# A change to a kernel

A Trainium2 kernel in raw Bass. Each change is traced through the code before it is run; then its result is given, and at the end why.

## The inputs

From the reference program:

~~~python
kernel_name = 'mk_perceiver_d2_seqx_r4_3bd6bf'
~~~

The reference program's inputs, by name, type and shape:

~~~text
x: float32 [1, 128, 256]
ctx_1024: float32 [1, 12544, 256]
mask_BxS2_bk0: bool [1, 12544]
L0_xattn_Wq: float32 [256, 1024]
L0_xattn_Wkv: float32 [256, 2048]
L0_xattn_Wo: float32 [1024, 256]
L0_xattn_bo: float32 [256]
L0_attn_alpha: float32 []
L0_attn_Wq: float32 [256, 256]
L0_attn_bq: float32 [256]
L0_attn_Wk: float32 [256, 256]
L0_attn_bk: float32 [256]
L0_attn_Wv: float32 [256, 256]
L0_attn_bv: float32 [256]
L0_attn_W_o: float32 [16, 16, 16]
L0_attn_Wfc: float32 [256, 256]
L0_attn_bfc: float32 [256]
L0_ffn_Wg: float32 [256, 8]
L0_ffn_bg: float32 [8]
L0_ffn_W1: float32 [8, 256, 512]
L0_ffn_b1: float32 [8, 512]
L0_ffn_W2: float32 [8, 512, 256]
L0_ffn_b2: float32 [8, 256]
L1_xattn_W: float32 [256, 256]
L1_xattn_b: float32 [256]
L1_attn_W_xproj: float32 [256, 96]
L1_attn_W_dt: float32 [64, 256]
L1_attn_b_dt: float32 [256]
L1_attn_A_log: float32 [256, 16]
L1_attn_D: float32 [256]
L1_ffn_gate_w: float32 [32, 256]
L1_ffn_gate_bias: float32 [32]
L1_ffn_expert_gate: float32 [32, 128, 256]
L1_ffn_expert_up: float32 [32, 128, 256]
L1_ffn_expert_down: float32 [32, 256, 128]
L1_ffn_shared_gate: float32 [256, 256]
L1_ffn_shared_up: float32 [256, 256]
L1_ffn_shared_down: float32 [256, 256]
~~~

## The kernel

This version passes the check below. Parts that the changes do not touch are left out, as marked.

~~~python
from contextlib import ExitStack
import concourse.bass as bass
from concourse import mybir
F32 = mybir.dt.float32
F32R = mybir.dt.float32r
BF16 = mybir.dt.bfloat16
I32 = mybir.dt.int32
U8 = mybir.dt.uint8
ALU = mybir.AluOpType
ACT = mybir.ActivationFunctionType
AX_X = mybir.AxisListType.X
P = 128
D = 256
KT = D // P
EPS = 1e-5
BIG = 1e30
NT = 7
CK = NT * P
HK = CK // 2
H0, DH0 = 16, 64
H1, DH1 = 16, 16
HPT = P // DH1
E0, F0 = 8, 512
E1, F1 = 32, 128
NS1 = 2
# ... lines 26 to 32 stand in the diff
        ps = top.enter_context(nc.psum_tensor("ps", [P, 8, 512], F32))
        named = {}
        def sem(name):
            if name not in named:
                named[name] = top.enter_context(nc.semaphore(name))
            return named[name]
        count = {}
        def link(eng, ins, name):
            count[name] = count.get(name, 0) + 1
            ins.then_inc(sem(name), 1)
            eng.wait_ge(sem(name), count[name])
        v = {}
        def keep(name, shape, dt=F32):
            v[name] = sb(name, shape, dt)
            return v[name]
        res = keep("res", [P, D])
        xn = keep("xn", [P, D])
        xnT = keep("xnT", [P, KT, P])
        st6 = keep("st6", [P, 6])
        mv = keep("mv", [P, 2])
        vare = keep("vare", [P, 1])
        sd = keep("sd", [P, 1])
        rstd = keep("rstd", [P, 1])
        ident = keep("ident", [P, P])
        keep("ones", [P, P])
        keep("row0", [P, P])
        keep("tri", [P, P])
        keep("hmask", [P, HPT])
        keep("below", [P, E1, E1])
        keep("disti", [P, 2, P], I32)
        keep("dist", [P, P])
        keep("brow", [1, 3 * D])
        for name in ("aq", "ak", "av", "afc"):
            keep(name, [P, KT, D])
        keep("awo", [P, KT, DH1])
        keep("abqk", [P, 2 * KT])
        keep("alpha", [P, 1])
        keep("zero", [P, 1])
        keep("wg0", [P, KT, E0])
        keep("bg", [P, E0])
        keep("b2", [E0, D])
        keep("wx", [P, KT, D])
        keep("bx", [P, KT])
        keep("wxp", [P, KT, DTR + 2 * NST])
        keep("wdt", [DTR, D])
        keep("bdt", [1, D])
        keep("dskip", [P, D])
        keep("wr1", [P, KT, E1])
        keep("br1", [P, E1])
        def norm_vector(dve, n):
            if n > 0:
                dve.wait_ge(sem("res_ready"), n)
            link(dve, nc.vector.bn_stats(st6[:, :], res[:, :]), "norm_chain")
            link(dve, nc.vector.bn_aggr(mv[:, :], st6[:, :]), "norm_chain")
            nc.vector.tensor_scalar(vare[:, :], mv[:, 1:2], EPS, None, ALU.add).then_inc(sem("var_ready"), 1)
            dve.wait_ge(sem("sd_ready"), n + 1)
            link(dve, nc.vector.reciprocal(rstd[:, :], sd[:, :]), "norm_chain")
            nc.vector.tensor_scalar(xn[:, :], res[:, :], mv[:, 0:1], rstd[:, 0:1], ALU.subtract,
                                    ALU.mult).then_inc(sem("xn_ready"), 1)
            dve.wait_ge(sem("xn_turned"), n + 1)
            nc.vector.tensor_copy(xnT[:, :, :], ps[:, 7, 0:D].rearrange("p (k q) -> p k q", k=KT)).then_inc(
                sem("xnT_ready"), 1)
        def norm_scalar(act, n):
            act.wait_ge(sem("var_ready"), n + 1)
            nc.scalar.activation(sd[:, :], vare[:, :], ACT.Sqrt).then_inc(sem("sd_ready"), 1)
        def norm_tensor(pe, n):
            pe.wait_ge(sem("xn_ready"), n + 1)
            for k in range(KT):
                mm = nc.tensor.transpose(ps[:, 7, k * P:(k + 1) * P], xn[:, k * P:(k + 1) * P], ident[:, :])
            mm.then_inc(sem("xn_turned"), 1)
            pe.wait_ge(sem("xnT_ready"), n + 1)
        norms = (norm_vector, norm_scalar, norm_tensor)
        stage_context(nc, t, sb, sem, link, ps, norms, v)
        with ExitStack() as experts:
            v["wg"] = sb("wg", [P, KT, EA * F1], F32, experts)
            with ExitStack() as second:
                v["d_raw0"] = sb("d_raw0", [P, KT, CK], F32, second)
                for name, width in (("d_cTh", CK), ("d_cTl", CK), ("d_wxh", D), ("d_wxl", D)):
                    v[name] = sb(name, [P, KT, width], F32R, second)
                with ExitStack() as first:
                    v["w1"] = sb("w1", [P, KT, E0, F0], F32, first)
# ... lines 114 to 138 stand in the diff
def by_pair(x):
    return x[:, :, :].rearrange("p (m s) q -> p m s q", s=2)
def q_ps(ps):
    return ps[:, 0:2, :].rearrange("p b (m q) -> p (b m) q", q=P)
def stage_context(nc, t, sb, sem, link, ps, norms, v):
    norm_vector, norm_scalar, norm_tensor = norms
    res, xnT, ident, ones = v["res"], v["xnT"], v["ident"], v["ones"]
    chunks = t["ctxN"].shape[0]
    pairs = chunks // 2
    steps = H0 * 2
    last = pairs - 1
    PIECES = H0
    FIRST = 6
    SCALE = DH0 ** -0.5
    W = H0 * DH0
    with ExitStack() as keep:
        U = sb("U", [P, H0, D], F32, keep)
        den = sb("den", [P, H0], F32, keep)
        with ExitStack() as loop:
            flat = U[:, :, :].rearrange("p h d -> p (h d)")
            wq = flat[:, 0:KT * W].rearrange("p (k n) -> p k n", k=KT)
            wk = flat[:, KT * W:2 * KT * W].rearrange("p (k n) -> p k n", k=KT)
            qh = sb("qh", [P, H0, P], F32R, loop)
            ql = sb("ql", [P, H0, P], F32R, loop)
            K = sb("K", [P, H0, CK], F32R, loop)
            raw = sb("raw", [P, CK * KT], F32, loop)
            rawT = raw[:, :].rearrange("p (k n) -> p k n", k=KT)
            rawN = raw[:, :].rearrange("p (t d) -> p t d", t=NT)
            cTh = [sb(f"cTh{i}", [P, KT, CK], F32R, loop) for i in range(2)]
            cTl = [sb(f"cTl{i}", [P, KT, CK], F32R, loop) for i in range(2)]
            cNh = [sb(f"cNh{i}", [P, NT, D], F32R, loop) for i in range(2)]
            cNl = [sb(f"cNl{i}", [P, NT, D], F32R, loop) for i in range(2)]
            prob = sb("prob", [P, 2, HK], F32, loop)
            pTh = sb("pTh", [P, CK], F32R, loop)
            pTl = sb("pTl", [P, CK], F32R, loop)
            nm = sb("nm", [P, 2, H0], F32, loop)
            nmx = sb("nmx", [P, 1], F32, loop)
            al = sb("al", [P, 2], F32, loop)
            rs = sb("rs", [P, 2], F32, loop)
            rden = sb("rden", [P, H0], F32, loop)
            with ExitStack() as keys:
                wkh = sb("wkh", [P, KT, W], F32R, keys)
                wkl = sb("wkl", [P, KT, W], F32R, keys)
            wv = sb("wv", [P, KT, W], F32, loop)
            wo = sb("wo", [P, H0 // 2, D], F32, loop)
            UT = raw[:, 0:2 * D].rearrange("p (s k q) -> p s k q", s=2, k=KT)
            oT = raw[:, 2 * D:2 * D + H0 // 2 * P].rearrange("p (m q) -> p m q", q=P)
            S = [ps[:, 2 * i:2 * i + 2, 0:HK] for i in range(2)]
            pT_ps = ps[:, 4:6, :].rearrange("p b n -> p (b n)")[:, 0:CK]
            O = ps[:, 6, 0:D]
            halves = (slice(0, DH0), slice(DH0, P))
            def piece_bank(g, first):
                return 4 + g % 4 if first else 7
            def piece_of(g, s):
                return 2 * (g // 2) + s, slice((g % 2) * HK, (g % 2 + 1) * HK)
            with nc.Block() as block:
                @block.sync
                def _(sp):
                    sp.dma_start(res[:, :], t["x"]).then_inc(sem("x_in"), 16)
                    sp.dma_start(wq, t["wq0"]).then_inc(sem("wq_in"), 16)
                    sp.dma_start(rawT[:, :, :], t["ctxT"][0]).then_inc(sem("rawT_in"), 16)
                    sp.dma_start(wk, t["wk0"]).then_inc(sem("wk_in"), 16)
                    sp.wait_ge(sem("cT_ready"), 1)
                    sp.dma_start(rawN[:, :, :], t["ctxN"][0]).then_inc(sem("rawN_in"), 16)
                    with sp.Fori(1, chunks) as c:
                        sp.wait_ge(sem("cN_ready"), c)
                        sp.dma_start(rawT[:, :, :], t["ctxT"][bass.ds(c, 1)].rearrange("o p k n -> p (o k) n")).then_inc(sem("rawT_in"), 16)
                        sp.wait_ge(sem("cT_ready"), c + 1)
                        sp.dma_start(rawN[:, :, :], t["ctxN"][bass.ds(c, 1)].rearrange("o p k n -> p (o k) n")).then_inc(sem("rawN_in"), 16)
                    sp.wait_ge(sem("piece_done"), PIECES * chunks)
                    sp.dma_start(wv[:, :, :], t["wv0"]).then_inc(sem("post_in"), 16)
                    sp.dma_start(wo[:, :, :], t["wo0"]).then_inc(sem("post_in"), 16)
                @block.gpsimd
                def _(pool):
                    def nought(x):
                        return v["zero"][:, 0:1].unsqueeze(2).broadcast_to([P, x.shape[1], x.shape[2]])
                    def split(raw, hi, lo, ready, n):
                        nc.gpsimd.tensor_tensor(hi[:, :, :], raw[:, :, :], nought(raw), ALU.add).then_inc(sem("split_hi"), 1)
                        pool.wait_ge(sem("split_hi"), n)
                        nc.gpsimd.tensor_tensor(lo[:, :, :], raw[:, :, :], hi[:, :, :].bitcast(F32),
# ... lines 219 to 321 left out
                def _(dve):
# ... lines 323 to 399 left out
                    nc.vector.tensor_tensor(res[:, :], res[:, :], ps[:, 0, 0:D], ALU.add).then_inc(sem("res_ready"), 1)
# ... lines 401 to 469 left out
                                    pe.wait_ge(sem("pTl_ready"), i * steps + (u + 1))
                                for k in range(NT):
                                    mm = nc.tensor.matmul(O, p[:, k * P:(k + 1) * P], cn[:, k, :],
                                                          start=(n == 0), stop=(n == 3 * NT - 1))
                                    n += 1
                            mm.then_inc(sem("pv_done"), 1)
                            if not makes and g % 2 == 0 and g > 0:
                                turn(g // 2 - 1)
                    def turn(m):
                        if m == 0:
                            pe.wait_ge(sem("kl_ready"), PIECES * chunks)
                        else:
                            pe.wait_ge(sem("oT_ready"), m)
                        pe.wait_ge(sem("U_scaled"), m + 1)
                        for s in range(2):
                            for k in range(KT):
                                col = s * D + k * P
                                mm = nc.tensor.transpose(ps[:, 7, col:col + P], U[:, 2 * m + s, k * P:(k + 1) * P],
                                                         ident[:, :])
                        mm.then_inc(sem("U_turned"), 1)
                    def project(m):
                        if m == 0:
                            pe.wait_ge(sem("post_in"), 48)
                        pe.wait_ge(sem("UT_ready"), m + 1)
                        for s in range(2):
                            for k in range(KT):
                                mm = nc.tensor.matmul(ps[0:DH0, 7, s * P:(s + 1) * P],
                                                      wv[:, k, (2 * m + s) * DH0:(2 * m + s + 1) * DH0], UT[:, s, k, :],
                                                      start=(k == 0), stop=(k == KT - 1))
                        mm.then_inc(sem("projected"), 1)
                    with pe.Fori(0, last) as i:
                        round_of(i, False)
                    round_of(last, True)
                    pe.wait_ge(sem("consts_ready"), 1)
                    pe.wait_ge(sem("oT_ready"), H0 // 2 - 1)
                    nc.tensor.matmul(ps[:, 0, 0:D], ones[0:1, :], v["brow"][0:1, 0:D], start=True, stop=False)
                    for m in range(H0 // 2):
                        if m == H0 // 2 - 1:
                            turn(m)
                            project(m)
                            pe.wait_ge(sem("oT_ready"), m + 1)
                        mm = nc.tensor.matmul(ps[:, 0, 0:D], oT[:, m, :], wo[:, m, :], start=False,
                                              stop=(m == H0 // 2 - 1))
                    mm.then_inc(sem("y0_done"), 1)
def stage_mix1(nc, t, sb, sem, link, ps, norms, v):
    norm_vector, norm_scalar, norm_tensor = norms
    res, xnT, ident = v["res"], v["xnT"], v["ident"]
    wg, wu, wd, below = v["wg"], v["wu"], v["wd"], v["below"]
    FACTOR = 2.5
    EB = 4
    blocks = [range(e, min(e + EB, EA)) for e in range(0, EA, EB)]
    with ExitStack() as own:
        sc = sb("f_sc", [P, E1], F32, own)
        ch = sb("f_ch", [P, E1], F32, own)
        best = sb("f_best", [P, GR, 8], F32, own)
        gs = sb("f_gs", [P, GR], F32, own)
        gsel = sb("f_gsel", [P, GR], F32, own)
        grank = sb("f_grank", [P, GR], F32, own)
        gw = sb("f_gw", [P, GR, GR], F32, own)
        gt = sb("f_gt", [P, GR, GR], F32, own)
        top = sb("f_top", [P, TE], F32, own)
        over = sb("f_over", [P, E1], F32, own)
        same = sb("f_same", [P, E1], F32, own)
        PAD = E1 // 2
        run = [sb(f"f_run{i}", [P, PAD + E1], F32, own) for i in range(2)]
        sel = sb("f_sel", [P, E1], F32, own)
        one = sb("f_one", [P, 2], F32, own)
        comb = sb("f_comb", [P, EA], F32, own)
        gate = [sb(f"f_gate{i}", [P, EB * F1], F32, own) for i in range(2)]
        act_ = [sb(f"f_act{i}", [P, EB, P], F32, own) for i in range(2)]
        acc = [res[:, :], sb("f_acc", [P, D], F32, own)[:, :]]
        def y_of(n, j):
            return ps[:, 4 + 2 * (n % 2) + j // 2, (j % 2) * D:(j % 2 + 1) * D]
        with nc.Block() as block:
            @block.vector
            def _(dve):
                for i in range(2):
                    nc.vector.memset(run[i][:, 0:PAD], 0.0)
                norm_vector(dve, 5)
                def gated(n):
# ... lines 550 to 556 stand in the diff
                link(dve, nc.vector.tensor_scalar(sc[:, :], sc[:, :], 1.0, None, ALU.add), "mix1_chain")
                link(dve, nc.vector.reciprocal(sc[:, :], sc[:, :]), "mix1_chain")
                link(dve, nc.vector.tensor_tensor(ch[:, :], sc[:, :], v["br1"][:, :], ALU.add), "mix1_chain")
                for k in range(GR):
                    ins = nc.vector.max(best[:, k, :], ch[:, k * 8:(k + 1) * 8])
                link(dve, ins, "mix1_chain")
                link(dve, nc.vector.tensor_tensor(gs[:, :], best[:, :, 0], best[:, :, 1], ALU.add), "mix1_chain")
                rank_select(nc, dve, link, "mix1_chain", gs[:, :], GR, TG, gw[:, :, :], gt[:, :, :], grank[:, :],
                            gsel[:, :], below)
                link(dve, nc.vector.tensor_tensor(ch[:, :].rearrange("p (g e) -> p g e", g=GR),
                                                  ch[:, :].rearrange("p (g e) -> p g e", g=GR),
                                                  gsel[:, :].unsqueeze(2).broadcast_to([P, GR, E1 // GR]), ALU.mult), "mix1_chain")
                gated(0)
                link(dve, nc.vector.max(top[:, :], ch[:, :]), "mix1_chain")
                link(dve, nc.vector.tensor_scalar(run[0][:, PAD:], ch[:, :], top[:, TE - 1:TE], None, ALU.is_equal), "mix1_chain")
                link(dve, nc.vector.tensor_scalar(over[:, :], ch[:, :], top[:, TE - 1:TE], None, ALU.is_gt), "mix1_chain")
                nc.vector.tensor_reduce(one[:, 0:1], over[:, :], AX_X, ALU.add)
                nc.vector.tensor_copy(same[:, :], run[0][:, PAD:])
                a, shift = 0, 1
                while shift < E1:
                    link(dve, nc.vector.tensor_tensor(run[1 - a][:, PAD:], run[a][:, PAD:],
                                                      run[a][:, PAD - shift:PAD + E1 - shift], ALU.add), "mix1_chain")
                    a, shift = 1 - a, 2 * shift
                link(dve, nc.vector.tensor_scalar(sel[:, :], run[a][:, PAD:], one[:, 0:1], float(TE), ALU.add,
                                                  ALU.is_le), "mix1_chain")
                link(dve, nc.vector.tensor_tensor(sel[:, :], sel[:, :], same[:, :], ALU.mult), "mix1_chain")
                link(dve, nc.vector.tensor_tensor(sel[:, :], sel[:, :], over[:, :], ALU.add), "mix1_chain")
                gated(1)
                link(dve, nc.vector.tensor_tensor(sel[:, :], sel[:, :], sc[:, :], ALU.mult), "mix1_chain")
                link(dve, nc.vector.tensor_reduce(one[:, 0:1], sel[:, :], AX_X, ALU.add), "mix1_chain")
                link(dve, nc.vector.tensor_scalar(one[:, 0:1], one[:, 0:1], 1e-20, None, ALU.add), "mix1_chain")
                link(dve, nc.vector.reciprocal(one[:, 1:2], one[:, 0:1]), "mix1_chain")
                nc.vector.memset(comb[:, E1:EA], 1.0)
                nc.vector.tensor_scalar(comb[:, 0:E1], sel[:, :], one[:, 1:2], FACTOR, ALU.mult,
# ... lines 591 to 598 stand in the diff
                        else:
                            if e > 1:
                                dve.wait_ge(sem("y5_added"), e - 1)
# ... lines 602 to 610 stand in the diff
            def _(act):
                norm_scalar(act, 5)
                act.wait_ge(sem("logits1_done"), 1)
                nc.scalar.activation(sc[:, :], ps[:, 6, 0:E1], ACT.Exp, scale=-1.0).then_inc(sem("logits1_exp"), 1)
                def silu(n):
                    b, w = n % 2, len(blocks[n]) * F1
                    act.wait_ge(sem("gu_done"), n + 1)
                    if n >= 2:
                        act.wait_ge(sem("act_ready"), n - 1)
                    nc.scalar.activation(gate[b][:, 0:w], ps[:, b, 0:w], ACT.Silu).then_inc(sem("gate_ready"), 1)
                for n in range(len(blocks)):
                    silu(n)
            @block.tensor
            def _(pe):
                norm_tensor(pe, 5)
                for k in range(KT):
                    mm = nc.tensor.matmul(ps[:, 6, 0:E1], xnT[:, k, :], v["wr1"][:, k, :], start=(k == 0), stop=(k == KT - 1))
                mm.then_inc(sem("logits1_done"), 1)
                pe.wait_ge(sem("mix1_in"), 32)
                pe.wait_ge(sem("wd_in"), 16)
                def gate_up(n):
                    if n >= 2:
                        pe.wait_ge(sem("act_ready"), n - 1)
                    for bank, m in ((n % 2, wg), (2 + n % 2, wu)):
                        for j, e in enumerate(blocks[n]):
                            for k in range(KT):
                                mm = nc.tensor.matmul(ps[:, bank, j * P:(j + 1) * P], m[:, k, e * F1:(e + 1) * F1],
                                                      xnT[:, k, :], start=(k == 0), stop=(k == KT - 1))
                    mm.then_inc(sem("gu_done"), 1)
                def down(n):
                    pe.wait_ge(sem("act_ready"), n + 1)
# ... lines 642 to 649 stand in the diff
                    if n + 1 < len(blocks):
                        gate_up(n + 1)
                    down(n)
def stage_scan(nc, t, sb, sem, link, ps, norms, v):
    norm_vector, norm_scalar, norm_tensor = norms
    res, xn, xnT, ones, tri = v["res"], v["xn"], v["xnT"], v["ones"], v["tri"]
    LOG_EPS, CLAMP = -7.0, 20.0
    BD = 64
    NB = D // BD
    W = BD * NST
    with ExitStack() as own:
        ea = sb("e_ea", [P, D * NST], F32, own)
        dtT = sb("e_dtT", [DTR, P], F32, own)
        bc = sb("e_bc", [P, 2 * NST], F32, own)
        z = sb("e_z", [P, D], F32, own)
        pos = sb("e_pos", [P, D], F32, own)
        u = sb("e_u", [P, D], F32, own)
        s1 = sb("e_s", [P, D], F32, own)
        s2 = sb("e_s2", [P, D], F32, own)
        poly = sb("e_poly", [P, D], F32, own)
        delta = sb("e_delta", [P, D], F32, own)
        dx = sb("e_dx", [P, D], F32, own)
        y = sb("e_y", [P, D], F32, own)
        la = [sb(f"e_la{i}", [P, W], F32, own) for i in range(NB)]
        R = [sb(f"e_R{i}", [P, W], F32, own) for i in range(2)]
        inv = [sb(f"e_inv{i}", [P, W], F32, own) for i in range(2)]
        g = [sb(f"e_g{i}", [P, W], F32, own) for i in range(2)]
        def cn(x):
            return x.rearrange("p (c n) -> p c n", n=NST)
        def over_states(x):
            return x.unsqueeze(2).broadcast_to([P, BD, NST])
        def over_channels(x):
            return x.unsqueeze(1).broadcast_to([P, BD, NST])
        def bank2(n):
            return ps[:, n:n + 2, :].rearrange("p b n -> p (b n)")
        with nc.Block() as block:
            @block.sync
            def _(sp):
                sp.dma_start(ea[:, :], t["alog"].partition_broadcast(P)).then_inc(sem("alog_in"), 16)
                sp.dma_start(v["wu"][:, :, :], t["wu1"]).then_inc(sem("mix1_in"), 16)
                sp.dma_start(v["wd"][:, :, :], t["wd1"]).then_inc(sem("wd_in"), 16)
            @block.gpsimd
            def _(pool):
                def inputs(n):
                    b, cols = n % 2, slice(n * BD, (n + 1) * BD)
                    if n >= 2:
                        pool.wait_ge(sem("sum_done"), n - 1)
                    nc.gpsimd.tensor_tensor(cn(g[b][:, :]), over_states(dx[:, cols]), over_channels(bc[:, 0:NST]),
                                            ALU.mult).then_inc(sem("g_ready"), 1)
                pool.wait_ge(sem("dx_ready"), 1)
                pool.wait_ge(sem("bc_ready"), 1)
                inputs(0)
                pool.wait_ge(sem("ea_done"), 1)
                for n in range(2, NB):
                    nc.gpsimd.tensor_tensor(cn(la[n][:, :]), over_states(delta[:, n * BD:(n + 1) * BD]),
                                            cn(ea[:, n * W:(n + 1) * W]), ALU.mult).then_inc(sem("la_product"), 1)
                inputs(1)
                for n in range(NB):
                    b = n % 2
                    pool.wait_ge(sem("R_ready"), n + 1)
                    nc.gpsimd.tensor_tensor(cn(R[b][:, :]), cn(R[b][:, :]), over_channels(bc[:, NST:2 * NST]),
                                            ALU.mult).then_inc(sem("CR_ready"), 1)
                    if n + 2 < NB:
                        inputs(n + 2)
            @block.scalar
            def _(act):
                norm_scalar(act, 4)
                act.wait_ge(sem("absz_ready"), 1)
                nc.scalar.activation(u[:, :], u[:, :], ACT.Exp, scale=-1.0).then_inc(sem("u_ready"), 1)
                act.wait_ge(sem("alog_in"), 16)
                nc.scalar.activation(ea[:, :], ea[:, :], ACT.Exp).then_inc(sem("ea_done"), 1)
                for n in range(NB):
                    b = n % 2
                    act.wait_ge(sem("neg_ready"), n + 1)
                    nc.scalar.activation(inv[b][:, :], inv[b][:, :], ACT.Exp).then_inc(sem("inv_ready"), 1)
                    if n >= 2:
                        act.wait_ge(sem("y4_ready"), n - 1)
                    nc.scalar.activation(R[b][:, :], bank2(2 * b), ACT.Exp).then_inc(sem("R_ready"), 1)
            @block.vector
            def _(dve):
# ... lines 730 to 748 left out
                dve.wait_ge(sem("late_in"), 96)
                link(dve, nc.vector.tensor_tensor(y[:, :], xn[:, :], v["dskip"][:, :], ALU.mult), "scan_chain")
                link(dve, nc.vector.tensor_tensor(res[:, :], res[:, :], y[:, :], ALU.add), "scan_chain")
# ... lines 752 to 788 left out
                nc.vector.tensor_tensor(res[:, :], res[:, :], y[:, :], ALU.add).then_inc(sem("res_ready"), 1)
            @block.tensor
            def _(pe):
                norm_tensor(pe, 4)
                pe.wait_ge(sem("late_in"), 96)
# ... lines 794 to 827 left out
def stage_relu_context(nc, t, sb, sem, link, ps, norms, v):
    norm_vector, norm_scalar, norm_tensor = norms
    res, xnT, ident, wx, bx = v["res"], v["xnT"], v["ident"], v["wx"], v["bx"]
    chunks = t["ctxN"].shape[0]
    last = chunks // 2 - 1
    with ExitStack() as own:
# ... lines 834 to 856 left out
        S = ps[:, 2:4, 0:HK]
# ... lines 858 to 866 left out
        with nc.Block() as block:
# ... lines 868 to 905 left out
            def _(act):
# ... lines 907 to 912 left out
                act.wait_ge(sem("wx_in"), 32)
# ... lines 914 to 963 left out
            def _(dve):
# ... lines 965 to 1034 left out
                nc.vector.scalar_tensor_tensor(res[:, :], U[:, :], rden[:, 0:1], res[:, :], ALU.mult,
                                               ALU.add).then_inc(sem("res_ready"), 1)
            @block.tensor
            def _(pe):
# ... lines 1039 to 1066 left out
                for g in range(KG):
                    if g == 2:
                        norm_tensor(pe, 3)
                        pe.wait_ge(sem("wx_in"), 32)
# ... lines 1071 to 1140 left out
def stage_mix0(nc, t, sb, sem, link, ps, norms, v):
    norm_vector, norm_scalar, norm_tensor = norms
    res, xnT, ident = v["res"], v["xnT"], v["ident"]
    w1, w2, b1 = v["w1"], v["w2"], v["b1"]
    FT = F0 // P
    with ExitStack() as own:
        hT = [sb(f"c_hT{i}", [P, FT, P], F32, own) for i in range(2)]
        acc = [res[:, :], sb("c_acc", [P, D], F32, own)[:, :]]
# ... lines 1149 to 1157 left out
        with nc.Block() as block:
            @block.gpsimd
            def _(pool):
                pool.wait_ge(sem("wx_in"), 32)
# ... lines 1162 to 1171 left out
            def _(dve):
                norm_vector(dve, 2)
                dve.wait_ge(sem("logits0_done"), 1)
                dve.wait_ge(sem("router0_in"), 48)
# ... lines 1176 to 1187 left out
                def add(e):
                    dve.wait_ge(sem("y2_part"), e + 1)
                    y, w = ps[:, 4 + e % 2, 0:D], comb[:, e:e + 1]
                    if e == 1:
                        ins = nc.vector.tensor_scalar(acc[1], y, w, None, ALU.mult)
                    else:
                        if e > 1:
                            dve.wait_ge(sem("y2_added"), e - 1)
                        ins = nc.vector.scalar_tensor_tensor(acc[e % 2], y, w, acc[e % 2], ALU.mult, ALU.add)
                    ins.then_inc(sem("y2_added"), 1)
# ... lines 1198 to 1208 left out
                nc.vector.tensor_tensor(res[:, :], res[:, :], acc[1], ALU.add).then_inc(sem("res_ready"), 1)
            @block.scalar
            def _(act):
# ... lines 1212 to 1223 left out
                act.wait_ge(sem("b1_in"), 16)
# ... lines 1225 to 1228 left out
            def _(pe):
                norm_tensor(pe, 2)
                pe.wait_ge(sem("router0_in"), 48)
# ... lines 1232 to 1250 left out
                pe.wait_ge(sem("w1_in"), 16)
                hidden(0)
                hidden(1)
                pe.wait_ge(sem("w2_in"), 16)
# ... lines 1255 to 1263 left out
def stage_band(nc, t, sb, sem, link, ps, norms, v):
    norm_vector, norm_scalar, norm_tensor = norms
    res, xnT, ident, ones, row0, hmask, dist = (v[n] for n in ("res", "xnT", "ident", "ones", "row0", "hmask", "dist"))
    SCALE = DH1 ** -0.5
    MAX_W, MIN_W = 120.0, 24.0
    with ExitStack() as own:
# ... lines 1270 to 1292 left out
        with nc.Block() as block:
            @block.sync
            def _(sp):
                sp.dma_start(v["wg0"][:, :, :], t["wg0"]).then_inc(sem("router0_in"), 16)
                sp.dma_start(v["bg"][:, :], t["bg"].partition_broadcast(P)).then_inc(sem("router0_in"), 16)
                sp.dma_start(v["b2"][:, :], t["b2"]).then_inc(sem("router0_in"), 16)
                sp.dma_start(v["w1"][:, :, :, :], t["w1"]).then_inc(sem("w1_in"), 16)
                sp.dma_start(v["b1"][:, :], t["b1"]).then_inc(sem("b1_in"), 16)
                sp.dma_start(v["w2"][:, :, :], t["w2"]).then_inc(sem("w2_in"), 16)
                sp.dma_start(v["wx"][:, :, :], t["wx"]).then_inc(sem("wx_in"), 16)
                sp.dma_start(v["bx"][:, :], t["bx"]).then_inc(sem("wx_in"), 16)
                sp.dma_start(v["d_raw0"][:, :, :], t["ctxT"][0]).then_inc(sem("dctx_in0"), 16)
                sp.dma_start(v["wxp"][:, :, :], t["wxp"]).then_inc(sem("late_in"), 16)
                sp.dma_start(v["wdt"][:, :], t["wdt"]).then_inc(sem("late_in"), 16)
                sp.dma_start(v["bdt"][:, :], t["bdt"]).then_inc(sem("late_in"), 16)
                sp.dma_start(v["dskip"][:, :], t["dskip"].partition_broadcast(P)).then_inc(sem("late_in"), 16)
                sp.dma_start(v["wr1"][:, :, :], t["wr1"]).then_inc(sem("late_in"), 16)
                sp.dma_start(v["br1"][:, :], t["br1"].partition_broadcast(P)).then_inc(sem("late_in"), 16)
                sp.dma_start(v["wg"][:, :, :], t["wg1"]).then_inc(sem("mix1_in"), 16)
# ... lines 1312 to 1317 left out
            def _(dve):
# ... lines 1319 to 1380 left out
                nc.vector.tensor_tensor(res[:, :], res[:, :], ps[:, 1, 0:D], ALU.add).then_inc(sem("res_ready"), 1)
# ... lines 1382 to 1484 left out
def kernel(**inputs):
# ... lines 1486 to 1495 left out
    build(nc, t, out)
    r = _run(nc, [{f"in_{k}": a for k, a in arrays.items()}], core_ids=[0])
    return np.asarray(r.results[0]["out"]).reshape(1, P, D)
~~~

## The check

Each version is built for the chip and then run in the instruction-level simulator with its race detector on. The run must end, and the outputs must be finite and agree with the reference within bounds. A version can fail by a data race, a semaphore race, a deadlock, NaN or inf, wrong values, a read of memory that it has not written, or a refusal by the build. The simulator fills memory that was never written with NaN and refuses most reads of bytes that still belong to an earlier tile.

## Change 1, to the kernel above

~~~diff
--- before.py
+++ after.py
@@ -26,7 +26,7 @@
 EA = E1 + NS1
 GR, TG, TE = 4, 2, 8
 NST, DTR = 16, 64
-def build(nc, t, out, stop=9):
+def build(nc, t, out):
     with ExitStack() as top:
         def sb(name, shape, dt=F32, ctx=top):
             return ctx.enter_context(nc.sbuf_tensor(name, shape, dt))
@@ -114,25 +114,17 @@
                     v["w2"] = sb("w2", [P, E0 * F0 // P, D], F32, first)
                     v["b1"] = sb("b1", [P, E0 * F0 // P], F32, first)
                     stage_band(nc, t, sb, sem, link, ps, norms, v)
-                    if stop > 2:
-                        stage_mix0(nc, t, sb, sem, link, ps, norms, v)
-                if stop > 3:
-                    stage_relu_context(nc, t, sb, sem, link, ps, norms, v)
+                    stage_mix0(nc, t, sb, sem, link, ps, norms, v)
+                stage_relu_context(nc, t, sb, sem, link, ps, norms, v)
             v["wu"] = sb("wu", [P, KT, EA * F1], F32, experts)
             v["wd"] = sb("wd", [P, EA, D], F32, experts)
-            if stop > 4:
-                stage_scan(nc, t, sb, sem, link, ps, norms, v)
-            if stop > 5:
-                stage_mix1(nc, t, sb, sem, link, ps, norms, v)
-            finish(nc, sem, res, out, min(stop, 6))
+            stage_scan(nc, t, sb, sem, link, ps, norms, v)
+            stage_mix1(nc, t, sb, sem, link, ps, norms, v)
+            finish(nc, sem, res, out, 6)
 def finish(nc, sem, res, out, stages):
     with nc.Block() as block:
         @block.sync
         def _(sp):
-            if stages < 6:
-                for n, c in (("mix1_in", 32), ("w1_in", 16), ("w2_in", 16), ("b1_in", 16), ("router0_in", 48), ("late_in", 16 * 6), ("wx_in", 32), ("wd_in", 16 * (stages > 4))):
-                    if c:
-                        sp.wait_ge(sem(n), c)
             sp.wait_ge(sem("res_ready"), stages)
             sp.dma_start(out[:, :], res[:, :]).then_inc(sem("out_stored"), 16)
             sp.wait_ge(sem("out_stored"), 16)
@@ -550,7 +542,7 @@
                     b, w = n % 2, len(blocks[n]) * P
                     dve.wait_ge(sem("gate_ready"), n + 1)
                     if n >= 2:
-                        dve.wait_ge(sem("y5_part"), n - 1)
+                        dve.wait_ge(sem("y5_part"), EB * (n - 1))
                     nc.vector.tensor_tensor(act_[b][:, :, :].rearrange("p e q -> p (e q)")[:, 0:w], gate[b][:, 0:w],
                                             ps[:, 2 + b, 0:w], ALU.mult).then_inc(sem("act_ready"), 1)
                 dve.wait_ge(sem("logits1_exp"), 1)
@@ -591,8 +583,8 @@
                                         ALU.mult).then_inc(sem("mix1_chain_done"), 1)
                 dve.wait_ge(sem("mix1_chain_done"), 1)
                 def add(n):
-                    dve.wait_ge(sem("y5_part"), n + 1)
                     for j, e in enumerate(blocks[n]):
+                        dve.wait_ge(sem("y5_part"), e + 1)
                         y, w = y_of(n, j), comb[:, e:e + 1]
                         if e == 1:
                             ins = nc.vector.tensor_scalar(acc[1], y, w, None, ALU.mult)
@@ -602,9 +594,9 @@
                             ins = nc.vector.scalar_tensor_tensor(acc[e % 2], y, w, acc[e % 2], ALU.mult, ALU.add)
                         ins.then_inc(sem("y5_added"), 1)
                 for n in range(len(blocks)):
+                    add(n)
                     if n + 2 < len(blocks):
                         gated(n + 2)
-                    add(n)
                 dve.wait_ge(sem("y5_added"), EA)
                 nc.vector.tensor_tensor(res[:, :], res[:, :], acc[1], ALU.add).then_inc(sem("res_ready"), 1)
             @block.scalar
@@ -642,8 +634,8 @@
                     if n >= 2:
                         pe.wait_ge(sem("y5_added"), EB * (n - 1))
                     for j, e in enumerate(blocks[n]):
-                        mm = nc.tensor.matmul(y_of(n, j), act_[n % 2][:, j, :], wd[:, e, :], start=True, stop=True)
-                    mm.then_inc(sem("y5_part"), 1)
+                        nc.tensor.matmul(y_of(n, j), act_[n % 2][:, j, :], wd[:, e, :], start=True,
+                                         stop=True).then_inc(sem("y5_part"), 1)
                 gate_up(0)
                 pe.wait_ge(sem("logits1_exp"), 1)
                 for n in range(len(blocks)):
~~~

### Trace

1. The diff, in order.
   - `def build(nc, t, out)` drops the `stop` parameter.
   - The `if stop > ...` guards go. `finish` is called with 6.
   - `finish` loses its `if stages < 6` waits.
   - `gated(n)`: the wait on `y5_part` moves from `n - 1` to `EB * (n - 1)`. It guards `act_[b]`.
   - `add(n)`: the wait on `y5_part` moves into the expert loop, as `e + 1`. It guards the reads of PSUM banks 4 to 7.
   - The vector loop now runs `add(n)` before `gated(n + 2)`.
   - `down(n)`: each expert's matmul increments `y5_part`, in place of one increment per block.

2. Do the removed guards and the removed `finish` block take a needed wait away? The old default was `stop=9`, so every guard was true. `min(9, 6)` is 6, so `if stages < 6` was false and its waits were never emitted. The call `build(nc, t, out)` passes three arguments. The emitted program is the same here.

3. Do the new counts of `y5_part` agree? `EA = E1 + NS1 = 34` and `EB = 4`, so `blocks` has 9 entries: eight of 4 experts and the last, 32 and 33. The tensor queue issues experts 0 to 33 in order, and the Trainium skill's TensorE page states that matmuls start and complete in program order. So `y5_part >= e + 1` means that expert e has landed. The total is 34, and the last wait is `33 + 1`. Only the tensor engine increments it, so no other source can meet the wait. The counts agree.

4. Is `act_[b]` still safe in `gated`? For n = 2 the wait is `EB * 1 = 4`: experts 0 to 3 are done, which are the readers of `act_[0]` in `down(0)`. For n = 5 it is 16, which covers block 3 (experts 12 to 15), the last reader of `act_[1]`. For n = 8 it is 28, which covers block 6 (24 to 27). `EB * (n - 1)` closes this reuse.

5. Can the reordered vector loop deadlock? Before the loop the vector engine issues `gated(0)` and `gated(1)`, so `act_ready` reaches 2.
   - First trip: `add(0)` needs `y5_part` 1 to 4 from `down(0)`. The tensor engine runs `gate_up(0)`, waits on `logits1_exp`, runs `gate_up(1)` (no wait), then `down(0)` with `act_ready >= 1`. All are available. Then `gated(2)` needs `gate_ready >= 3`, from `silu(2)` with `gu_done >= 3` and `act_ready >= 1`. `gate_up(2)` needs `act_ready >= 1` and does not depend on `add`.
   - `down(2)` needs `act_ready >= 3`, from `gated(2)` in trip 0, and `y5_added >= 4`, from `add(0)`. Both precede `add(2)` on the vector queue.
   - Middle trip 4: `add(4)` needs `down(4)`, which needs `act_ready >= 5` (`gated(4)`, trip 2) and `y5_added >= 12` (`add(2)`).
   - Last: `gate_up(8)` needs `act_ready >= 7`, given by `gated(6)` in trip 4. `down(8)` needs `act_ready >= 9` from `gated(8)` in trip 6 and `y5_added >= 28` from `add(6)`. Trips 7 and 8 have no `gated`.
   No cycle appears.

6. Are the gate and up banks still held apart? `gate_up(n)` writes banks `n % 2` and `2 + n % 2` after `act_ready >= n - 1`, so `gated(n - 2)` has read bank `2 + b`, and it had waited on `gate_ready`, so ScalarE had read bank `b`. The move of `gated` later in the vector queue only delays these. This ordering stands.

7. Is the reuse of the y banks across blocks held? `down(n)` for n >= 2 waits on `y5_added >= EB * (n - 1)`. For n = 2 that is 4, so every read of block 0 in banks 4 and 5 is over. For n = 3 it is 8, covering block 1 in banks 6 and 7. Closed across blocks.

8. What holds a read of one expert apart from the write of the next inside a block? `y_of(n, j)` is `ps[:, 4 + 2 * (n % 2) + j // 2, (j % 2) * D:(j % 2 + 1) * D]` with D = 256. Block 0: expert 0 is in bank 4 columns 0 to 255, expert 1 in bank 4 columns 256 to 511, experts 2 and 3 in bank 5 likewise. So experts 0 and 1 share one 2 KiB bank, over all 128 partitions.
   The old `add(n)` began only when the block's last matmul had counted, so all four writes were over. The new one issues `dve.wait_ge(sem("y5_part"), e + 1)`, which for e = 0 is satisfied at 1. At that moment the tensor queue still has expert 1's matmul, with no wait between it and expert 0's. VectorE then runs `scalar_tensor_tensor` reading bank 4 columns 0 to 255 while the tensor engine writes bank 4 columns 256 to 511.

9. Does any other line order those two? For expert 1's write to follow the read, `down(0)` would need a wait on `y5_added` between j = 0 and j = 1; its waits stand before the loop, and for n = 0 there is only `act_ready >= 1`. For the read to follow the write, the vector engine would need `y5_part >= 2`; it has 1. The chain before `add(0)` waits on `logits1_exp` and `gate_ready`, neither of which comes after expert 1. So neither direction is ordered.
   In block 1 the pair is experts 4 and 5 in bank 6, with `y5_part >= 5`. In block 4, experts 16 and 17 in bank 4, with 17. In block 8, experts 32 and 33 in bank 4, with 33. Experts 2 and 3 of each full block repeat it in bank 5 or 7.

10. Do disjoint columns excuse it? The Trainium skill's PSUM page says that a TensorE write and a VectorE read in the same bank and quadrant at once raise a collision error, also at disjoint columns, and that colliding readers mostly get wrong data. Both accesses cover all four quadrants. The `start=True` of expert 1 clears only bits, so expert 0's bytes are not erased; the values would be right but for the conflict.
    The overlap is also likely in time: in a steady block the vector engine can be waiting at `y5_part >= e + 1` when expert e lands, just as the tensor engine goes on with e + 1.

11. Weighing. The counts, the reuse of `act_` and the queue order all close, and no NaN, deadlock or refusal shows. One fault remains: the unordered TensorE write and VectorE read in one PSUM bank, in every block and independent of values. The forecast is a failure by the race detector as a PSUM bank conflict, first possible between experts 0 and 1 in bank 4.

Verdict before the run: it fails with a data race (chance of passing: 8 in 100).

### Result

The version failed with a data race.

~~~text
PsumBankConflict: PSUM bank conflict (core 0): DVE READ(ps) and the earlier PE WRITE(ps) both use PSUM bank 4, partitions 0-31, and nothing orders them: the earlier instruction is PE instruction #9952 and engine DVE is only synchronized with PE instructions through #9951.
Prior Instruction I-6976 :  PE Matmult out=[dt.float32@ps_set+2304:[[4096, 128], [1, 256]]] in=[dt.float32@wd_set+256:[[8704, 128], [1, 256]], dt.float32@f_act0_set+128:[[512, 128], [1, 128]]] start_tensor_calc=True stop_tensor_calc=True tile_size=(128, 128) tile_position=(0, 0)  update:S[y5_part]++1
Current Instruction I-6778 : DVE TensorScalarPtr wait:S[y5_part]>=1 out=[dt.float32@res_set:[[256, 128], [1, 256]]] in=[dt.float32@ps_set+2048:[[4096, 128], [1, 256]], dt.float32@f_comb_set:[[34, 128], [1, 1]], dt.float32@res_set:[[256, 128], [1, 256]]] op0=AluOpType.mult reverse0=False op1=AluOpType.add reverse1=False apply_transpose=False is_tensor_scalar_addr=False is_scalar_tensor_tensor=True is_tensor_tensor_scan=False negate_second_output=False  update:S[y5_added]++1
~~~

## Trying a fix

Step 8 found it: `wait:S[y5_part]>=1` is the read of expert 0 at `ps_set+2048`; PE #9952 writes expert 1 at `+2304`, also bank 4, and DVE has observed only #9951. Each read must wait for both experts of its bank: 2 for experts 0 and 1.

~~~diff
--- before.py
+++ after.py
@@ -585,5 +585,5 @@
                 def add(n):
                     for j, e in enumerate(blocks[n]):
-                        dve.wait_ge(sem("y5_part"), e + 1)
+                        dve.wait_ge(sem("y5_part"), e - e % 2 + 2)
                         y, w = y_of(n, j), comb[:, e:e + 1]
                         if e == 1:
~~~

Every block starts at a multiple of 4 and has an even length, so experts e - e % 2 and its successor fill one bank. The last wait is 34, equal to the total. `down` holds no wait inside a block, so no cycle is added. Later blocks reuse a bank only after `y5_added`. The small risk is a conflict in other reordered gate or up traffic that the first one hid. Chance of passing: 93 in 100.

The patched version passed the check.

The pass confirms that no reported conflict is left on the checked run; the patched version was not run on a chip. The patch cures the fault: the first read of a bank now follows both writes. The sentence that each read must wait for both experts names one cure, not the only one: the odd expert's matmul could instead wait on `y5_added` for the even expert's read. It gives up only the overlap of an even expert's read with its neighbour's matmul. A bank for each expert through `y_of` would need eight banks where four alternate.

## Why change 1 failed

The rule comes from the Trainium skill's PSUM page: two engines must not touch one bank and quadrant at once, disjoint columns included. Before the change, `dve.wait_ge(sem("y5_part"), n + 1)` over a whole block protected the bank.

A run on the chip can go wrong when the two overlap: that page reports error 1004 and wrong read data. Not run.

The trace in hindsight. The forecast was right. Steps 8 and 9 decided it: they named the pair, the wait that is met too early and the lack of any order either way. Recounted: 34 experts in 9 blocks, the `y5_part` thresholds 4, 16 and 28 of step 4, and the `y5_added` thresholds 4, 8, 12 and 28 all hold. The result confirms the unordered pair in block 0; the later pairs in step 9 were not reported, since the run stopped at the first. The patched version keeps `add` before `gated` and ends, so this order alone does not deadlock. Steps 8 and 9 rest on printed lines: the body of `rank_select` is left out, but its call stands before `gated(0)`, without which expert 1's matmul cannot issue. Step 3's statement that only the tensor engine increments `y5_part` cannot be checked in the left-out lines.

To carry over. When a semaphore that guarded a group of matmuls is made to count each one, check whether two of the outputs share a PSUM bank and quadrant. Another engine's read and each write there must then be ordered one way or the other, disjoint columns included: the reader waits for the last write of the group into that bank, or the later write waits for the read.
